# A change to a kernel

A Trainium2 kernel in raw Bass. Each change is traced through the code before it is run; then its result is given, and at the end why.

## The inputs

From the reference program:

~~~python
kernel_name = 'mk_macaron_d4_jaxref_r8_d9d932'
~~~

The reference program's inputs, by name, type and shape:

~~~text
L0_attn_x: float32 [4, 512, 128]
L0_attn_qkv_w: float32 [384, 128]
L0_attn_qkv_b: float32 [384]
L0_attn_proj_w: float32 [128, 128]
L0_attn_proj_b: float32 [128]
L0_attn_rel_pos_emb: float32 [255, 128]
L0_ffn_gate_w: float32 [8, 128]
L0_ffn_w1: float32 [8, 128, 512]
L0_ffn_b1: float32 [8, 512]
L0_ffn_w2: float32 [8, 512, 128]
L0_ffn_b2: float32 [8, 128]
L1_attn_Wq1: float32 [64, 128]
L1_attn_Wk1: float32 [64, 128]
L1_attn_Wq2: float32 [128, 128]
L1_attn_Wk2: float32 [128, 128]
L1_attn_Wv: float32 [128, 128]
L1_attn_Wo: float32 [128, 128]
L1_attn_bo: float32 [128]
L1_ffn_gate_weight: float32 [8, 128]
L1_ffn_w_gate: float32 [8, 64, 128]
L1_ffn_w_up: float32 [8, 64, 128]
L1_ffn_w_down: float32 [8, 128, 64]
L1_ffn_ws_gate: float32 [128, 128]
L1_ffn_ws_up: float32 [128, 128]
L1_ffn_ws_down: float32 [128, 128]
L2_attn_W_in: float32 [128, 256]
L2_attn_b_in: float32 [256]
L2_attn_W_out: float32 [128, 128]
L2_attn_b_out: float32 [128]
L2_ffn_w_gate: float32 [8, 128]
L2_ffn_w_in: float32 [8, 512, 128]
L2_ffn_w_out: float32 [8, 128, 512]
L3_attn_ln_gamma: float32 [128]
L3_attn_ln_beta: float32 [128]
L3_attn_W_qkv: float32 [384, 128]
L3_attn_b_qkv: float32 [384]
L3_attn_W_out: float32 [128, 128]
L3_attn_b_out: float32 [128]
L3_ffn_wg: float32 [128, 8]
L3_ffn_w1: float32 [8, 128, 512]
L3_ffn_b1: float32 [8, 512]
L3_ffn_w2: float32 [8, 512, 128]
L3_ffn_b2: float32 [8, 128]
~~~

## The kernel

This version passes the check below. Parts that the changes do not touch are left out, as marked.

~~~python
from contextlib import ExitStack
import concourse.bass as bass
from concourse import mybir
from concourse.bass import IndirectOffsetOnAxis
F32 = mybir.dt.float32
BF16 = mybir.dt.bfloat16
F16 = mybir.dt.float16
U32 = mybir.dt.uint32
ALU = mybir.AluOpType
ACT = mybir.ActivationFunctionType
AX = mybir.AxisListType.X
P = 128
# ... lines 13 to 15 left out
GROUP = T // P
# ... lines 17 to 40 left out
class LayerNormSems:
    def __init__(self, sem, twice=False, gate=None):
        self.stats, self.moments, self.var_eps = sem("ln_stats"), sem("ln_moments"), sem("ln_var_eps")
        self.rstd, self.xn = sem("ln_rstd"), sem("ln_rows")
# ... lines 45 to 79 left out
def ln_rows(g, v, s, b, src=None):
    src = g.x if src is None else src
    for h in range(2):
        v.wait_ge(s.rstd, 2 * b + h + 1)
        for i in range(GROUP * b + PAIR * h, GROUP * b + PAIR * (h + 1)):
            g.nc.vector.tensor_scalar(g.xn[:, i, 0:D], src[:, i, 0:D], g.moments[:, i, 0:1],
                                      g.rstd[:, i:i + 1], ALU.subtract, ALU.mult).then_inc(s.xn, 1)
class TwofoldNorm:
# ... lines 88 to 107 left out
    def rows(self, v, b):
        g, nc, s, cols = self.g, self.g.nc, self.s, slice(GROUP * b, GROUP * (b + 1))
        v.wait_ge(s.rstd, b + 1)
        for i in range(GROUP * b, GROUP * (b + 1)):
            nc.vector.tensor_scalar(g.xn[:, i, 0:D], g.x[:, i, :], g.moments[:, i, 0:1], self.rstd[:, 1, i:i + 1],
                                    ALU.subtract, ALU.mult).then_inc(s.xn, 1)
# ... lines 114 to 116 left out
    def residual(self, act, b):
        g, s = self.g, self.s
        act.wait_ge(s.xn, GROUP * (b + 1))
# ... lines 120 to 123 left out
def ln_transpose(g, pe, s, b, bank, one_bank=False):
    if one_bank and b >= 1:
        pe.wait_ge(s.xnt if s.gate is None else s.logits, b)
    for j in range(GROUP):
        if j % PAIR == 0:
            pe.wait_ge(s.xn, GROUP * b + j + PAIR)
        mm = g.nc.tensor.transpose(bank[:, j * P:(j + 1) * P], g.xn[:, GROUP * b + j, 0:D], g.ident[:])
# ... lines 131 to 178 left out
class Lead:
# ... lines 180 to 185 left out
        self.ln = LayerNormSems(sem, gate=g.gates[:, 0, :])
# ... lines 187 to 200 left out
        g, ln = self.g, self.ln
# ... lines 202 to 219 left out
    def scalar(self, act):
        g = self.g
        act.wait_ge(self.masked, 6)
        g.nc.scalar.copy(g.xn[:, :, D], g.token[:, 0:TILES]).then_inc(self.numbered, 1)
# ... lines 224 to 227 left out
        g, nc, ln, routing = self.g, self.g.nc, self.ln, self.routing
# ... lines 229 to 253 left out
    def gpsimd(self, pool, near):
        g, nc, beside = self.g, self.g.nc, self.beside
        after = lambda ins: self.after(pool, ins)
# ... lines 257 to 264 left out
        after(nc.gpsimd.affine_select(out=g.uptob[:], in_=g.onesb[:], compare_op=ALU.is_ge, fill=0.0,
                                      base=0, pattern=[[1, P]], channel_multiplier=-1))
# ... lines 267 to 272 left out
        for b in range(B):
            self.routing.scatter(pool, 0, b, g.xn, near if b == B - 1 else None)
# ... lines 275 to 281 left out
        after(nc.gpsimd.affine_select(out=g.mask_kq[:], in_=g.mask_kq[:], compare_op=ALU.is_ge, fill=MASKED,
                                      base=0, pattern=[[1, P]], channel_multiplier=-1))
        after(nc.gpsimd.memset(g.mask_qk[:], 0.0))
        after(nc.gpsimd.affine_select(out=g.mask_qk[:], in_=g.mask_qk[:], compare_op=ALU.is_ge, fill=MASKED,
                                      base=0, pattern=[[-1, P]], channel_multiplier=1))
# ... lines 287 to 308 left out
class Routing:
# ... lines 310 to 383 left out
    def copy_second(self, act, b):
        tiles = slice(GROUP * b, GROUP * (b + 1))
        self.g.nc.scalar.copy(self.g.second_rows[:, tiles, 0:D], self.g.xn[:, tiles, 0:D]).then_inc(self.second_rows_ready, 1)
# ... lines 387 to 469 left out
def moe_capacity(g, name, routing, routed, w1, b1, w2, b2, last=False, twice=False, gate=None, beside=None, prefetch=None,
# ... lines 471 to 478 left out
    with ExitStack() as ctx:
        sem = semaphores(g, name)
        sb = lambda n, shape, dt=F32: ctx.enter_context(nc.sbuf_tensor(f"{name}_{n}", shape, dt))
        ln = None if last else LayerNormSems(sem, twice, gate)
# ... lines 483 to 893 left out
        def _(pool):
            if lead:
                lead.gpsimd(pool, near)
            for pair in pairs:
                for b in pair:
                    routing.scatter(pool, 0, b, g.xn, near if choices == 1 and b == B - 1 else None,
# ... lines 900 to 918 left out
            if not last:
                for b in range(B):
                    if follow and b == 2:
                        follow.low(pool)
# ... lines 923 to 940 left out
def ffn1(g, name, weights, gate=None, prefetch=None, fill=(), begun=None):
    nc, a = g.nc, g.a
    routed, chunks = 4, FFN_CHUNKS
    with ExitStack() as ctx:
        sem = semaphores(g, name)
        sb = lambda n, shape, dt=F32: ctx.enter_context(nc.sbuf_tensor(f"{name}_{n}", shape, dt))
        ln = LayerNormSems(sem, gate=gate)
# ... lines 948 to 981 left out
        def _(pe):
            def begin(k):
# ... lines 984 to 991 left out
                if (b, c) == (3, 0):
                    pe.wait_ge(begun.taken, GROUP)
                    pe.wait_ge(begun.outer_ready[0], 1)
                    begun.turn_outer(pe, 0, 0, turn_bank)
                if (b, c) == (3, 1):
                    pe.wait_ge(ln.xnt, 2)
                    pe.wait_ge(begun.outer_ready[1], 1)
                    begun.turn_outer(pe, 0, 1, xnt_bank)
                if (b, c) == (3, 2):
                    pe.wait_ge(begun.rem_ready, 1)
                    pe.wait_ge(begun.outer_ready[0], 2)
                    begun.turn_outer(pe, 1, 0, turn_bank)
                if (b, c) == (3, 4):
                    pe.wait_ge(begun.rem_ready, 3)
                    pe.wait_ge(begun.outer_ready[1], 2)
                    begun.turn_outer(pe, 1, 1, turn_bank)
            def begin_more():
                pe.wait_ge(begun.outer_ready[0], 3)
                begun.turn_outer(pe, 2, 0, cb_bank)
                pe.wait_ge(begun.rem_ready, 4)
                pe.wait_ge(begun.outer_ready[1], 3)
# ... lines 1013 to 1101 left out
                begun.middle(act, 1, 1)
                begun.high_from_bank(act, 2, 1, turn_bank)
                for t in range(PAIR):
                    begun.take_tile(act, 1, t, g_bank[t])
            for k, (b, c) in enumerate(units):
                act.wait_ge(g_psum, k + 1)
                if k >= 2:
                    act.wait_ge(gated, k - 1)
                nc.scalar.activation(silu[:, k % 2, :], g_bank[k % 2][:], ACT.Silu).then_inc(silu_done, 1)
                if k == 1:
                    copy_combine(0)
                    copy_combine(1)
                if c == 4 and b >= 1:
                    ln_columns(g, act, ln, b - 1, xnt_bank)
                if c == 1 and b >= 2:
                    ln_copy_logits(g, act, ln, b - 2, xnt_bank)
                if begun:
                    begin(b, c)
            ln_copy_logits(g, act, ln, B - 2, xnt_bank)
            if begun:
                begin_more()
            ln_columns(g, act, ln, B - 1, xnt_bank)
            ln_copy_logits(g, act, ln, B - 1, xnt_bank)
            if begun:
                for t in range(PAIR, GROUP):
                    begun.take_tile(act, 1, t, u_bank[t - PAIR])
        @block.vector
        def _(v):
            n = [0]
            def after(ins):
                n[0] += 1
                ins.then_inc(route, 1)
                v.wait_ge(route, n[0])
            nc.vector.memset(combine_parts[:].bitcast(F32), 0.0).then_inc(weights_ready, 1)
            v.wait_ge(scores_done, 1)
            first_max(g, after, scores[:], best[:, 0, :], work[:], onehot[:, 0, :, :])
            after(nc.vector.scalar_tensor_tensor(others[:], onehot[:, 0, :, :], MASKED, scores[:], ALU.mult, ALU.add))
            first_max(g, after, others[:], best[:, 1, :], work[:], onehot[:, 1, :, :])
            after(nc.vector.tensor_tensor(denom[:], best[:, 0, :], best[:, 1, :], ALU.add))
            after(nc.vector.tensor_scalar(denom[:], denom[:], 1e-20, None, ALU.add))
            after(nc.vector.reciprocal(denom[:], denom[:]))
            after(nc.vector.tensor_tensor(work[:], onehot[:, 0, :, :], onehot[:, 1, :, :], ALU.add))
            after(nc.vector.scalar_tensor_tensor(work[:], scores[:], 2.5, work[:], ALU.mult, ALU.mult))
            after(nc.vector.tensor_tensor(combine[:], work[:], denom[:, :, None].to_broadcast([P, TILES, E]), ALU.mult))
            part = lambda k: combine_parts[:, :, k * E:(k + 1) * E]
            v.wait_ge(weights_ready, 1)
            after(nc.vector.tensor_copy(part(0), combine[:]))
            after(nc.vector.tensor_tensor(combine[:], combine[:], part(0), ALU.subtract))
            after(nc.vector.tensor_copy(part(1), combine[:]))
            nc.vector.tensor_tensor(part(2), combine[:], part(1), ALU.subtract).then_inc(weights_ready, 1)
            def add(b):
                v.wait_ge(y_psum, b + 1)
                rows = g.x[:, GROUP * b:GROUP * (b + 1), :].rearrange("p t d -> p (t d)")
                nc.vector.scalar_tensor_tensor(rows, y_bank[:], 0.5, rows, ALU.mult, ALU.add).then_inc(summed, 1)
                v.wait_ge(summed, b + 1)
            m = 0
            for k, (b, c) in enumerate(units):
                v.wait_ge(silu_done, k + 1)
                v.wait_ge(u_psum, k + 1)
                dst = hid[:, b % 2, c, :]
                if c == 0 and b >= 2:
                    v.wait_ge(y_psum, b - 1)
                if c < routed:
                    if k >= 2:
                        v.wait_ge(hidden, k - 1)
                    nc.vector.tensor_tensor(prod[:, k % 2, :], silu[:, k % 2, :], u_bank[k % 2][:],
                                            ALU.mult).then_inc(gated, 1)
                    m += 1
                    v.wait_ge(gated, k + 1)
                    v.wait_ge(cb_psum, m)
                    nc.vector.tensor_tensor(dst, prod[:, k % 2, :], cb_bank[:], ALU.mult).then_inc(hidden, 1)
                else:
                    nc.vector.tensor_tensor(dst, silu[:, k % 2, :], u_bank[k % 2][:], ALU.mult).then_inc(hidden, 1)
                    nc.vector.memset(g.spare[:], 0.0).then_inc(gated, 1)
                if c == 0 and b >= 1:
                    add(b - 1)
                if c == 1 and b >= 1:
                    ln_stats(g, v, ln, b - 1)
                if c == 2 and b >= 1:
                    ln_rows(g, v, ln, b - 1)
# ... lines 1182 to 1187 stand in the diff
            ln_rows(g, v, ln, B - 1)
            if begun:
                begun.rest_from_bank(v, 2, 0, cb_bank)
                begun.rest_from_bank(v, 2, 1, turn_bank)
        @block.gpsimd
        def _(pool):
            outer = lambda G, side: begun.make_outer(pool, nc.gpsimd, G, side)
            if begun:
                begun.place_ones(pool)
                begun.zero_values(pool)
            for b in range(B):
                if begun and b == 2:
                    outer(0, 0)
# ... lines 1201 to 1217 stand in the diff
        sem = semaphores(g, name)
        self.g, self.products = g, products
        self.loaded = [sem(f"loaded{i}") for i in range(2)]
        self.product, self.copied = sem("product"), sem("copied")
        self.w_in = ctx.enter_context(g.nc.sbuf_tensor(f"{name}_in", [P, 2, 4 * CH, D], F32))
        self.w_out = ctx.enter_context(g.nc.sbuf_tensor(f"{name}_out", [P, 2, 4 * CH, D], F32))
    def load(self, sp, e):
        a, i, pair = self.g.a, e // 2, slice(2 * CH * (e % 2), 2 * CH * (e % 2 + 1))
        rows = slice(2 * e * HID, 2 * (e + 1) * HID)
        for dst, src in ((self.w_in, a["l2_w_in"]), (self.w_out, a["l2_w_out"])):
            sp.dma_start(dst[:, i, pair, :], src[rows, :].rearrange("(c p) d -> p c d", p=P)).then_inc(self.loaded[i], 16)
    def multiply(self, pe, banks):
        for i in range(2):
            pe.wait_ge(self.loaded[i], 64)
            for e in range(4):
                for c in range(CH):
                    mm = self.g.nc.tensor.matmul(banks[i][:, e * D:(e + 1) * D], self.w_in[:, i, e * CH + c, :],
                                                 self.w_out[:, i, e * CH + c, :], start=(c == 0), stop=(c == CH - 1))
            mm.then_inc(self.product, 1)
    def copy(self, act, banks):
        for i in range(2):
            act.wait_ge(self.product, i + 1)
            self.g.nc.scalar.copy(self.products[:, i, :], banks[i][:]).then_inc(self.copied, 1)
def ffn2(g, name, products, gate=None, prefetch=None, routing=None, begun=None):
    nc, a = g.nc, g.a
    with ExitStack() as ctx:
        sem = semaphores(g, name)
        sb = lambda n, shape, dt=F32: ctx.enter_context(nc.sbuf_tensor(f"{name}_{n}", shape, dt))
        ln = LayerNormSems(sem, gate=gate)
        route, partial = sem("route"), sem("partial_sums")
        exp_in, exp_out, y_psum, weighted = sem("exp_in"), sem("exp_out"), sem("y_psum"), sem("weights")
        scaled, halved, summed, added = sem("scaled"), sem("halved"), sem("scaled_summed"), sem("added")
        xnt, logits = g.xnt, g.logits
        others, work = sb("others", [P, TILES, E]), sb("work", [P, TILES, E])
        best = sb("best", [P, 2, TILES])
        onehot = sb("onehot", [P, 2, TILES, E])
        delta, denom = sb("delta", [P, TILES]), sb("denom", [P, TILES])
        gates = sb("gates", [P, 2, TILES])
        weight = sb("weight", [P, TILES, E])
        order = ((0, 0), (1, 0), (0, 1), (1, 1), (2, 0), (3, 0), (2, 1), (3, 1))
        pairs = ((0, 1), (2, 3))
        units = [(b, u) for b in range(B) for u in order]
        shares = sb("scaled_outputs", [P, 2, GROUP, GROUP, D])
        routed = B - 1 if routing else 0
        def read(b, u):
            tile, half = u
            if half == 0:
                return partial, 4 * GROUP * b + 2 * GROUP * (tile // 2) + 2 * (GROUP - 1) + tile % 2 + 1
            return scaled, GROUP * (GROUP * b + tile + 1)
        y_bank, rank_bank, xnt_bank = g.bank[0:6], g.bank[6], g.bank[7]
        Y = len(y_bank)
        bank_of = lambda b, u: y_bank[(len(order) * b + order.index(u)) % Y]
        block = ctx.enter_context(nc.Block(no_gpsimd_drain=True))
        @block.sync
        def _(sp):
            if prefetch:
                prefetch.load(sp)
        @block.tensor
        def _(pe):
            def count(b):
                if b >= 1:
                    pe.wait_ge(routing.taken[1], b)
                routing.count(pe, b, rank_bank)
            def count_second(b):
                pe.wait_ge(routing.taken[0], b + 1)
                routing.count_second(pe, b, b, rank_bank)
            for k, (b, u) in enumerate(units):
                i, half = GROUP * b + u[0], u[1]
                if k >= Y:
                    pe.wait_ge(*read(*units[k - Y]))
                nc.tensor.matmul(y_bank[k % Y][:], xnt[:, i * P:(i + 1) * P], products[:, half, :],
                                 start=True, stop=True).then_inc(y_psum, 1)
                at = k % len(order)
                if at == 3 and b >= 2:
                    ln_transpose(g, pe, ln, b - 2, xnt_bank, one_bank=True)
                if at == 5 and b >= 2:
                    ln_logits(g, pe, ln, b - 2, xnt_bank)
                if at == 7 and 0 <= b - 2 < routed:
                    count(b - 2)
                    count_second(b - 2)
# ... lines 1298 to 1419 left out
        def _(pool):
            if begun:
                begun.fill_decay(pool)
            for b in range(B):
                ln_rstd(g, pool, ln, b)
                if begun and b < 2:
                    pool.wait_ge(ln.xn, GROUP * (b + 1))
                    begun.add_bias(pool, b)
                if 0 <= b - 1 < routed:
                    routing.scatter(pool, 0, b - 1, g.xn, after=b - 1)
# ... lines 1430 to 1498 left out
        ln = LayerNormSems(sem, gate=gate)
# ... lines 1500 to 1693 left out
class AttentionStart:
# ... lines 1695 to 1737 left out
        for side, bias, scale in ((0, self.bq_scaled, self.scale), (1, self.weights.bk, 1.0)):
# ... lines 1739 to 1744 left out
        for side in range(2):
# ... lines 1746 to 1748 left out
        for side in range(2):
# ... lines 1750 to 1752 left out
    def low(self, pool):
        for side in range(2):
            pool.wait_ge(self.mid_ready, side + 1)
            self.g.nc.gpsimd.tensor_tensor(self.parts[:, side, 2, :], self.rest[:, side, :], self.parts[:, side, 1, :],
                                           ALU.subtract).then_inc(self.parts_ready, 1)
# ... lines 1758 to 1774 left out
        for side in range(2):
# ... lines 1776 to 1781 left out
        for side in range(2):
# ... lines 1783 to 1788 left out
class OuterStart:
    AHEAD = 3
    def __init__(self, g, ctx, name, weights, queries):
# ... lines 1792 to 1799 left out
        self.outer_ready = [sem("outer_products_q"), sem("outer_products_k")]
        self.outer_psum, self.outer_taken = sem("outer_products_turned"), sem("outer_products_taken")
        self.pj = sb("pj", [P, 2, GROUP, T])
        self.outer = sb("outer", [P, 2, 2, GROUP, P])
# ... lines 1804 to 1808 left out
    def make_outer(self, engine, ops, G, side):
        b, c = G // GROUPS, G % GROUPS
        engine.wait_ge(self.taken, GROUP * (b + 1))
        if G >= 2:
            engine.wait_ge(self.outer_psum, 2 * (G - 2) + side + 1)
        for t in range(GROUP):
            at1 = side * HEADS * R1 + c * GH * R1
            at2 = 2 * HEADS * R1 + side * HEADS * R2 + c * GH * R2
            one = self.pj[:, b % 2, t, at1:at1 + GH * R1].rearrange("p (j r) -> p r j", r=R1)
            two = self.pj[:, b % 2, t, at2:at2 + GH * R2].rearrange("p (j s) -> p s j", s=R2)
            wide = [P, R1, R2, GH]
            ins = ops.tensor_tensor(self.outer[:, G % 2, side, t, :].rearrange("p (r s j) -> p r s j", r=R1, s=R2),
                                    one[:, :, None, :].to_broadcast(wide),
                                    two[:, None, :, :].to_broadcast(wide), ALU.mult)
        ins.then_inc(self.outer_ready[side], 1)
# ... lines 1824 to 1832 left out
    def turn_outer(self, pe, G, side, bank):
        for t in range(GROUP):
            mm = self.g.nc.tensor.transpose(bank[:, t * P:(t + 1) * P], self.outer[:, G % 2, side, t, :], self.g.ident[:])
# ... lines 1836 to 1850 left out
    def low(self, pool, G, side):
        pool.wait_ge(self.mid_ready, 2 * G + side + 1)
        self.g.nc.gpsimd.tensor_tensor(self.parts[:, G % 2, side, 2 - 2 * side, :], self.rest[:, G % 2, side, :],
                                       self.parts[:, G % 2, side, 1, :], ALU.subtract).then_inc(self.parts_ready, 1)
# ... lines 1855 to 1873 left out
        for side in range(2):
# ... lines 1875 to 1888 left out
def attention(g, name, kind, weights, gate, bias=None, routing=None, begun=None, later=None):
# ... lines 1890 to 1908 left out
    with ExitStack() as ctx:
# ... lines 1910 to 1913 left out
        ln = LayerNormSems(sem, gate=gate)
# ... lines 1915 to 1948 left out
        else:
            rest, parts, q_op, k_op = begun.rest, begun.parts, begun.q_op, begun.k_op
            op_loads, max_loads = begun.op_loads, 4
            outer_ready, outer_psum, outer_taken = begun.outer_ready, begun.outer_psum, begun.outer_taken
# ... lines 1953 to 1997 left out
        def _(pe):
# ... lines 1999 to 2157 left out
            def turn_outer(G, side, bank, last):
                pe.wait_ge(outer_ready[side], G + 1)
                bank_free(last, outer_taken, 2 * (G - begun.AHEAD) + side + 1)
# ... lines 2161 to 2246 left out
        def _(act):
# ... lines 2248 to 2272 left out
            def take_tile(b, t):
                for side in range(2):
                    act.wait_ge(outer_ready[side], GROUPS * (b - 1))
# ... lines 2276 to 2339 left out
        def _(v):
# ... lines 2341 to 2389 left out
            def take_values(b):
                v.wait_ge(v_psum, b + 1)
                if b == 0:
                    v.wait_ge(values_zeroed, 2 * 4)
                if b >= 2:
                    v.wait_ge(o_psum, GROUPS * (b - 1))
                nc.vector.tensor_tensor(values[:, b % 2, :, :, 0:HD],
                                        misc_bank[:].rearrange("p (t h d) -> p t h d", t=GROUP, h=HEADS),
                                        bv[:].rearrange("p (h d) -> p h d", d=HD)[:, None, :, :]
                                        .to_broadcast([P, GROUP, HEADS, HD]), ALU.add).then_inc(v_ready, 1)
            def outer_rest(G, side):
                v.wait_ge(hi_ready, 2 * G + side + 1)
                nc.vector.tensor_tensor(rest[:, G % 2, side, :], rest[:, G % 2, side, :], parts[:, G % 2, side, 2 * side, :],
                                        ALU.subtract).then_inc(rem_ready, 1)
            def route_next(r, q, turn):
                if q == 0:
                    if turn == 1:
                        v.wait_ge(ln.logits, r + 1)
                    if 1 <= turn <= routing.CHOOSE:
                        routing.choose_step(v, turn - 1, 0, r)
                elif q == 1:
                    if turn in (1, 2):
                        for step in ((0,), (1, 2))[turn - 1]:
                            routing.place_step(v, step, r, misc_bank)
                    if turn == 5 and routing.choices == 2:
                        routing.choose_step(v, 0, 1, r)
                        routing.choose_step(v, 1, 1, r)
                elif q == 2 and routing.choices == 2:
                    if turn in (0, 2):
                        for step in {0: (2, 3), 2: (4,)}[turn]:
                            routing.choose_step(v, step, 1, r)
                    if turn in (4, 6):
                        routing.place_second_step(v, {4: 0, 6: 1}[turn], r, misc_bank)
                elif q == 3 and routing.choices == 2:
                    if turn in (0, 1, 2):
                        for step in ((2,), (3, 4), (5,))[turn]:
                            routing.place_second_step(v, step, r, misc_bank)
            def split_turn(n, b, q, turn):
                done = 0 <= b - 1 < B
                if routing and 0 <= b - 2 < B - 1:
                    route_next(b - 2, q, turn)
                if turn == 1:
                    if q == 2 and done:
                        add_out(b - 1)
                        ln_tile_stats(g, v, ln, b - 1)
                elif turn == 2:
                    if 0 <= n - 2 < NG:
                        normalise(n - 2)
                    if q == 2 and done:
                        ln_moments(g, v, ln, b - 1)
                elif turn == 4:
                    if q == 2 and done:
                        ln_rows(g, v, ln, b - 1)
                elif turn == 5:
                    if q == 0 and 0 <= b + 1 < B:
                        take_values(b + 1)
            def outer_turn(n, b, q, turn):
                done, early = 0 <= b - 1 < B, n + 5 < GROUPS
                if turn == 0:
                    if q == 3 and done:
                        ln_moments(g, v, ln, b - 1)
                elif turn == 1:
                    if GROUPS <= n + 4 < NG:
                        outer_rest(n + 4, 1)
                elif turn == 2:
                    if 0 <= n - 2 < NG:
                        normalise(n - 2)
                elif turn == 4:
                    if q == 3 and done:
                        ln_rows(g, v, ln, b - 1)
                elif turn == 5:
                    if q == 2 and done:
                        add_out(b - 1)
                        ln_tile_stats(g, v, ln, b - 1)
                elif turn == 3:
                    if 0 <= n + 5 < NG:
                        outer_rest(n + 5, 0)
                        if early:
                            outer_rest(n + 5, 1)
            nc.vector.memset(max_parts[:], 0.0).then_inc(max_step, 1)
# ... lines 2470 to 2476 stand in the diff
                    if 0 <= n + 2 < NG:
                        row_maxima(n + 2, x)
                    if x in turn_at:
                        (split_turn if split else outer_turn)(n, b, q, turn_at[x])
        @block.gpsimd
        def _(pool):
            def high_outer(G, side):
                pool.wait_ge(outer_taken, 2 * (G - begun.AHEAD) + side + 1)
                if G >= 2:
                    pool.wait_ge(written, 32 * (G - 1))
                nc.gpsimd.tensor_copy(parts[:, G % 2, side, 2 * side, :], rest[:, G % 2, side, :]).then_inc(hi_ready, 1)
            def low_parts(b, side):
                k = 2 * b + side
                pool.wait_ge(taken, k + 1)
                pool.wait_ge(first_written, 16 * 6)
                begun.await_written(pool, b - 1)
                nc.gpsimd.tensor_copy(parts[:, side, 0, :], rest[:, side, :]).then_inc(hi_ready, 1)
                pool.wait_ge(hi_ready, k + 1)
                nc.gpsimd.tensor_tensor(rest[:, side, :], rest[:, side, :], parts[:, side, 0, :], ALU.subtract
                                        ).then_inc(rem_ready, 1)
                pool.wait_ge(rem_ready, k + 1)
                nc.gpsimd.tensor_copy(parts[:, side, 1, :], rest[:, side, :]).then_inc(mid_ready, 1)
                pool.wait_ge(mid_ready, k + 1)
                nc.gpsimd.tensor_tensor(parts[:, side, 2, :], rest[:, side, :], parts[:, side, 1, :], ALU.subtract
                                        ).then_inc(parts_ready, 1)
            def clear_later_keys(G):
                pool.wait_ge(probs_ready, 2 * X * (G + 1))
                for s in range(GROUP):
                    diagonal = probs[:, G % 2, :, offset[s]:offset[s] + P]
                    nc.gpsimd.affine_select(out=diagonal, in_=diagonal, compare_op=ALU.is_ge, fill=0.0, base=0,
                                            pattern=[[0, GH], [1, P]], channel_multiplier=-1).then_inc(later_keys_cleared, 1)
            def write_terms(b, side):
                if b >= 2:
                    for i in range(RING):
                        pool.wait_ge(op_loaded[i], 16 * op_loads * (b - 1))
                pool.wait_ge(parts_ready, 2 * b + side + 1)
                begun.write_side(pool, b, side, slice(0, P), begun.written)
            def add_bias(b):
                rows = g.x[:, GROUP * b:GROUP * (b + 1), :]
                if b == 0:
                    pool.wait_ge(loaded, weights.loads)
                nc.gpsimd.tensor_tensor(rows, rows, bo[:, None, :].to_broadcast([P, GROUP, D]), ALU.add).then_inc(biased, 1)
            for n, b, q in places:
                done = 0 <= b - 1 < B
                if q == 1 and done:
                    add_bias(b - 1)
                if split:
                    if routing.choices == 2 and q == 2 and 0 <= b - 2 < B - 1:
                        routing.scatter(pool, 0, b - 2, g.xn, after=b - 2)
                    if q == 2 and done:
                        ln_rstd(g, pool, ln, b - 1)
                    if q == 3 and 0 <= b - 2 < B - 1:
                        if routing.choices == 2:
                            routing.scatter(pool, 1, b - 2, g.second_rows)
                        else:
                            routing.scatter(pool, 0, b - 2, g.xn)
                    if q in (2, 3) and 1 <= b + 2 < B:
                        low_parts(b + 2, q - 2)
                        write_terms(b + 2, q - 2)
                    if kind == 0 and 0 <= n + 1 < FILL_PIECES:
                        pool.wait_ge(max_loaded[(n + 1) % 2], 16 * max_loads * ((n + 1) // 2 + 1))
                        write_untaken_piece(g, pool, 1, n + 1)
                else:
                    if 0 <= n - 1 < NG:
                        clear_later_keys(n - 1)
                    if q == 3 and done:
                        ln_rstd(g, pool, ln, b - 1)
                    if GROUPS <= n + 5 < NG:
                        begun.make_outer(pool, nc.gpsimd, n + 5, 1)
                    if 0 <= n + 5 < NG:
                        high_outer(n + 5, 0)
                        if n + 5 < GROUPS:
                            high_outer(n + 5, 1)
                    if 0 <= n + 4 < NG:
                        begun.low(pool, n + 4, 0)
                        if n + 4 < GROUPS:
                            begun.low(pool, n + 4, 1)
                    if GROUPS <= n + 6 < NG:
                        begun.make_outer(pool, nc.gpsimd, n + 6, 0)
                    if GROUPS <= n + 4 < NG:
                        begun.low(pool, n + 4, 1)
# ... lines 2558 to 2563 left out
class Shared:
    def __init__(self, nc, a, out):
# ... lines 2566 to 2571 left out
        self.xn = sb("normalised_rows", [P, TILES, D + 1])
# ... lines 2573 to 2707 left out
~~~

## The check

Each version is built for the chip and then run in the instruction-level simulator with its race detector on. The run must end, and the outputs must be finite and agree with the reference within bounds. A version can fail by a data race, a semaphore race, a deadlock, NaN or inf, wrong values, a read of memory that it has not written, or a refusal by the build. The simulator fills memory that was never written with NaN and refuses most reads of bytes that still belong to an earlier tile. The race detector takes semaphore waits and drains, with what follows from them, as order. Queue order serves between TensorE's matmuls and transposes, except in the row-tile case below; on another engine it does not order a compute instruction's write after an earlier compute instruction's read, whatever the distance. It also counts as data races, when nothing orders them, two engines on one PSUM bank and 32-partition quadrant, reads included; two matmuls from different row tiles of one tiling mode into one bank and quadrant; and two Pool instructions in which different Q7 cores both read or both write the same 16 partitions, the cores being counted from each operand's start partition. A wait on an engine's compute instruction covers its earlier compute instructions. Most reads of SBUF or PSUM bytes last written under another tensor's name are refused, padding included.

## Change 1, to the kernel above

~~~diff
--- before.py
+++ after.py
@@ -1182,6 +1182,8 @@
                 if begun and b == B - 1 and 1 <= c <= 3:
                     begun.rest_from_bank(v, (c - 1) // 2, (c - 1) % 2, xnt_bank if c == 2 else turn_bank)
             if begun:
+                v.wait_ge(begun.outer_ready[1], 2)
+                begun.make_outer(v, nc.vector, 2, 1)
                 begun.rest_from_bank(v, 1, 1, turn_bank)
             add(B - 1)
             ln_stats(g, v, ln, B - 1)
@@ -1201,17 +1203,15 @@
                     outer(0, 1)
                     outer(1, 0)
                 if begun and b == 3:
+                    pool.wait_ge(ln.xn, GROUP * b)
                     outer(1, 1)
                     begun.low(pool, 0, 0)
                     outer(2, 0)
                     begun.low(pool, 0, 1)
-                    outer(2, 1)
+                    begun.low(pool, 1, 0)
                     begun.copy_values(pool, 0)
-                    begun.low(pool, 1, 0)
                     begun.low(pool, 1, 1)
                 ln_rstd(g, pool, ln, b)
-            if begun:
-                outer(begun.AHEAD, 0)
 class ExpertProducts:
     STEPS = 4
     def __init__(self, g, ctx, name, products):
@@ -2470,7 +2470,8 @@
             v.wait_ge(max_step, 1)
             for n, b, q in places:
                 if not split and n == -2:
-                    begun.make_outer(v, nc.vector, begun.AHEAD, 1)
+                    for side in range(2):
+                        begun.make_outer(v, nc.vector, begun.AHEAD, side)
                 if 0 <= n + 1 < NG:
                     split_maxima(n + 1)
                 for x in range(X):
~~~

### Trace

1. Hunks in order.
   - ffn1 vector, after the unit loop: new `v.wait_ge(begun.outer_ready[1], 2)` and `make_outer(v, nc.vector, 2, 1)`, which writes `outer[:, 0, 1]` and increments `outer_ready[1]`.
   - ffn1 pool, b = 3: new `pool.wait_ge(ln.xn, GROUP * b)`; `outer(2, 1)` goes; `low(pool, 1, 0)` moves ahead of `copy_values`. The final `outer(AHEAD, 0)` goes.
   - attention vector, n = -2: both sides of G = 3 are made, writing `outer[:, 1, 0]` and `outer[:, 1, 1]`.

2. `make_outer(v, nc.vector, 2, 1)`: does the write of `outer[:, 0, 1]` meet the old reader? G = 2 waits `outer_psum` >= 2*(0)+1+1 = 2. The tensor queue turns (0,0), (0,1), (1,0), (1,1) in that order, so count 2 is the end of the transpose of (0,1). That transpose itself followed the Pool write through `outer_ready[1]` >= 1. The input `pj` half 0 is covered by `taken` >= GROUP. Both operands lie in SBUF at partition 0, and the same call already runs on this engine for G = 3.

3. Can different increments satisfy a wait on `outer_ready[1]`? Pool gives 1 and 2 from (0,1) and (1,1). Vector waits for 2 before giving 3. Tensor waits for 1 and 2 therefore see Pool only, and `pe.wait_ge(begun.outer_ready[1], 3)` needs Vector's increment. The new wait fixes the sequence.

4. The new `ln.xn` wait needs 4*3 = 12: is there a cycle? Vector reaches 12 in `ln_rows(..., 2)` at unit (3,2), needing `rstd` from `ln_rstd(2)`, which Pool issues at the end of b = 2. Tensor work up to (3,2) asks for `outer_ready[0]` >= 2 and `outer_ready[1]` >= 1, both made by Pool at b = 2. The first need of the delayed (1,1) is at tensor unit (3,4), after the matmuls that Vector's unit (3,2) uses. Vector's own wait for 2 comes after the loop. No cycle appears.

5. The end of ffn1: Pool runs (1,1), low(0,0), (2,0), low(0,1), low(1,0), `copy_values`, low(1,1), `ln_rstd(3)`. low(1,1) needs `mid_ready` >= 4, from `begun.middle(act, 1, 1)`, which follows Vector's `rest_from_bank(v, 1, 1, ...)`; before it Vector needs only Pool's (1,1). `begin_more` on the tensor queue needs (2,0), reached after low(0,0), and Vector's (2,1), already issued before rest(1,1). Vector waits for `ln_rstd(3)` only later, in `ln_rows(B - 1)`. The order of the four `parts_ready` increments is unchanged. The body of `copy_values` is left out; the printed lines show no dependence of `middle(1, 0)` on it.

6. Removed cover, first place: the old Pool (2,1) followed low(0,1), so `outer_ready[1]` >= 3 also implied that low(0,1) had read `rest[:, 0, 1]` before G = 2 rewrote it. What is left? Low(0,1)'s result in `parts` is sent out by DMA before G = 2 may overwrite that half; the printed `high_outer` waits `written` for 32*(G - 1) for this. A `written` count of 32 follows the DMAs and hence both `parts_ready` increments of G = 0. `outer_rest` waits `hi_ready` before touching `rest`. The bodies of `high_from_bank` and `rest_from_bank` are left out, so this closure leans on their printed counterparts. The old `outer_ready` cover could not stand for DMA completion, so a `written` wait is needed there in any case.

7. Removed cover, second place: Pool's old (3,0) came after low(1,0), low(1,1) and `copy_values`. Vector now makes (3,0), after its ffn1 work. `ln_rows(B - 1)` waits `rstd` for b = 3, incremented by `ln_rstd(3)`, which Pool issues after all of those. A wait on an engine's compute instruction covers its earlier compute instructions, so Vector's G = 3 products, and the transposes after them, follow these reads.

8. `outer_ready[0]`: Pool gives 1 to 3, Vector 4. That same `rstd` wait puts Vector's increment after Pool's third. The next is Pool's (4,0): at n = -2, `n + 6` = 4. Pool first runs `high_outer(3, 0)`, waiting `outer_taken` >= 1, which needs bank (3,0) transposed, and `turn_outer` waits `outer_ready[0]` >= 4. So 5 follows 4. (4,1) follows at n = -1, behind `high_outer(3, 1)`.

9. Buffers for G = 3: waits `outer_psum` >= 3 and >= 4 free `outer[:, 1, 0]` and `outer[:, 1, 1]`; both counts were reached in ffn1, so Vector cannot stall there. `take_tile` for b = 2 waits `outer_ready[side]` >= 4 on both sides before rewriting `pj` half 0, which now covers Vector's reads. A middle trip, G = 5, stays on Pool as before.

10. Weighing: no cycle, mixed count or uncovered overwrite shows. The riskiest new access is Vector's `outer[:, 0, 1]` product, closed by `engine.wait_ge(self.outer_psum, 2 * (G - 2) + side + 1)` and the new `outer_ready[1]` wait. The remaining doubt is the left-out bodies named in step 6. The forecast is a pass.

Verdict before the run: it passes the check (chance of passing: 83 in 100).

### Result

The version passed the check. It also gave the right result on a Trainium2 chip.

## Why change 1 passed

A near version failed with a semaphore race:

~~~text
SemaphoreRace: PE (I-9030) waits for semaphore $127 att1_outer_products_k >= 2, which can be met by Pool (I-9520) (incremented it to 2) and also by DVE (I-9440) (incremented it to 3): on hardware the wait may pass after either.
~~~

From that version to this one:

~~~diff
--- before.py
+++ after.py
@@ -1183,4 +1183,5 @@
                     begun.rest_from_bank(v, (c - 1) // 2, (c - 1) % 2, xnt_bank if c == 2 else turn_bank)
             if begun:
+                v.wait_ge(begun.outer_ready[1], 2)
                 begun.make_outer(v, nc.vector, 2, 1)
                 begun.rest_from_bank(v, 1, 1, turn_bank)
~~~

The weak place is `outer_ready[1]`, whose producers change engine. Pool still gives counts 1 and 2, from `outer(0, 1)` and `outer(1, 1)`. `make_outer(v, nc.vector, 2, 1)` on Vector now gives 3. Inside it, `engine.wait_ge(self.outer_psum, 2 * (G - 2) + side + 1)` asks only for 2, which proves that (0,1) was transposed. It says nothing about Pool's (1,1).

The added `v.wait_ge(begun.outer_ready[1], 2)` closes that gap: Vector cannot increment before Pool's second increment has landed, so each count has one source. Tensor's `pe.wait_ge(begun.outer_ready[1], 2)` then stands only for Pool's (1,1).

The near version lacks exactly that line. Its message names PE's wait for `att1_outer_products_k >= 2`, met by Pool (to 2) and also by DVE (to 3). Had Vector come first, PE could have turned (1,1) before Pool wrote it; that bad ordering on a chip is not run. The rule, from the message, is that a wait must not be reachable by an increment that it does not count and that is ordered neither after the wait nor after the increments it counts.

For G = 3, `ln_rows(B - 1)` waits `s.rstd`, which orders Vector's `outer_ready[0]` increment after Pool's third. The simulator and the chip run both gave the right result.

The trace in hindsight. The forecast was right. Step 3 decided it: it named the two producers and the new wait, and the near version's message confirms that this line carries the case. Steps 7 and 8 do the same work for `outer_ready[0]`, counts 3 (Pool), 4 (Vector) and 5 (Pool).

Recounted: `outer_psum` thresholds 2, 3 and 4; `ln.xn` 4*3 = 12; `written` 32*(2-1) = 32.

Step 6 rested on the left-out `high_from_bank` and `rest_from_bank`, step 5 on `copy_values`. Step 9's count 4 takes GROUPS as 4, which is not printed. The passing result shows that those places raised no fault in the run, without showing their lines.

To carry over. When one of several producers on a counting semaphore moves to another engine, check that its increment is ordered after the previous producer's count, or after each wait that does not count it; a wait that only frees the buffer, like `outer_psum` here, does not order the increments.
